# A change to a kernel

A Trainium2 kernel in Tile for eight cores. Each change is traced through the code before it is run; then its result is given, and at the end why.

## The inputs

From the reference program:

~~~python
kernel_name = 'mk_decoder_postln_d1_seqx_r8_4e7def'
~~~

The reference program's inputs, by name, type and shape, before any split over the cores:

~~~text
x: bfloat16 [128, 64, 128]
ctx_1024: bfloat16 [128, 64, 128]
L0_attn_Wq: bfloat16 [128, 128]
L0_attn_bq: bfloat16 [128]
L0_attn_Wk: bfloat16 [128, 128]
L0_attn_bk: bfloat16 [128]
L0_attn_Wv: bfloat16 [128, 128]
L0_attn_bv: bfloat16 [128]
L0_attn_Wg: bfloat16 [128, 128]
L0_attn_bg: bfloat16 [128]
L0_attn_Wo: bfloat16 [128, 128]
L0_attn_bo: bfloat16 [128]
L0_attn_gamma: bfloat16 [128]
L0_attn_beta: bfloat16 [128]
L0_xattn_wq_w: bfloat16 [128, 128]
L0_xattn_wq_b: bfloat16 [128]
L0_xattn_wk_w: bfloat16 [128, 128]
L0_xattn_wk_b: bfloat16 [128]
L0_xattn_wv_w: bfloat16 [128, 128]
L0_xattn_wv_b: bfloat16 [128]
L0_xattn_wo_w: bfloat16 [128, 128]
L0_xattn_wo_b: bfloat16 [128]
L0_ffn_w_qkv: bfloat16 [128, 384]
L0_ffn_w_o: bfloat16 [128, 128]
L0_ffn_g1: bfloat16 [128]
L0_ffn_b1: bfloat16 [128]
L0_ffn_wg: bfloat16 [128, 8]
L0_ffn_w1: bfloat16 [8, 128, 512]
L0_ffn_bb1: bfloat16 [8, 512]
L0_ffn_w2: bfloat16 [8, 512, 128]
L0_ffn_bb2: bfloat16 [8, 128]
L0_ffn_g2: bfloat16 [128]
L0_ffn_b2: bfloat16 [128]
~~~

## The kernel

This version passes the check below.

~~~python
import contextlib
import math
import ml_dtypes
import numpy as np
from concourse import mybir
BF = mybir.dt.bfloat16
F32 = mybir.dt.float32
ACTF = mybir.ActivationFunctionType
ALU = mybir.AluOpType
AX = mybir.AxisListType
NT = 1024
RS8 = 1.0 / math.sqrt(8.0)
ET_ = mybir.EngineType
MANUAL = None
NS = 4
FLAGT = 0.9999
GSETS = [(0, 1, 2), (3,)]
L1ACT = (0, 1)
W = NT // NS
NB = 16 // NS
NTI = 8 // NS
NG = 4 // NS
OFFS = [0, 4, 8, 12]
LNEXP = "natural_log_exp_and_others"
GELU = "gelu_apprx_tanh_and_others"
def input_shard_spec():
    ax = ("core_a", "core_b", "hbm")
    return {"x": (ax, None, None), "ctx_1024": (ax, None, None)}
def tables():
    p = np.arange(128)
    q = np.arange(64)
    ident = np.eye(128)
    cen = np.eye(128) - 1.0 / 128
    ones = np.full((128, 128), 1.0 / 128)
    cmask = (q[None, :] >= (p % 64)[:, None]).astype(np.float64)
    cb = np.concatenate([ident, cen, ones, cmask], axis=1).astype(ml_dtypes.bfloat16)
    pm = ((p[:, None] % 32) // 16 == np.arange(2)[None, :]).astype(np.float64)
    par = ((p[:, None] % 16) // 8 == np.arange(2)[None, :]).astype(np.float64)
    d = q[None, :] - (p % 64)[:, None]
    ret = np.where(d >= 0, np.power(0.99, np.maximum(d, 0)) * RS8, 0.0)
    eps = np.full((128, 1), 1e-5)
    cf = np.concatenate([pm, par, ret, eps, np.eye(128), np.where(d >= 0, 0.0, -1e30)], axis=1).astype(np.float32)
    return cb, cf
def kernel(tc, ins, outs):
    nc = tc.nc
    cb_np, cf_np = tables()
    cb_d = nc.inline_tensor(cb_np, name="cb_tab")
    cf_d = nc.inline_tensor(cf_np, name="cf_tab")
    V, S, T, G, SP = nc.vector, nc.scalar, nc.tensor, nc.gpsimd, nc.sync
    with (
        tc.sbuf_pool(name="const", bufs=1) as cp,
        tc.sbuf_pool(name="act", bufs=1) as ap_,
        tc.sbuf_pool(name="work", bufs=2) as wp,
    ):
        def after(inst, earlier):
            for e in earlier:
                tc.add_manual_dep(inst, e.name, mybir.DependencyInfo(mybir.DependencyClass.NoSync, mybir.DependencyReason.DATA), reason="order")
        acts = []
        def table(name):
            i = S.preload_act_table_set(name)
            after(getattr(i, "ins", i), acts)
            acts.clear()
            return getattr(i, "ins", i)
        def actq(**kw):
            i = S.activation(**kw)
            acts.append(getattr(i, "ins", i))
            return acts[-1]
        S.preload_act_table_set("sigmoid_and_others")
        xin = ap_.tile([128, 8, 128], BF, name="xin")
        cin = ap_.tile([128, 8, 128], BF, name="cin")
        cb = cp.tile([128, cb_np.shape[1]], BF, name="cb")
        cf = cp.tile([128, cf_np.shape[1]], F32, name="cf")
        xv = ins["x"].rearrange("b s d -> (b s) d").rearrange("(t p) d -> p t d", p=128)
        cv = ins["ctx_1024"].rearrange("b s d -> (b s) d").rearrange("(t p) d -> p t d", p=128)
        def wload(eng, key, shape=None, src=None, name=None):
            a = ins[key]
            t = cp.tile(shape or list(a.shape), BF, name=name or key)
            eng.dma_start(out=t[:], in_=src if src is not None else a[:, :])
            return t
        vec1 = ["L0_attn_bg", "L0_attn_bk", "L0_attn_bq"]
        vec2 = ["L0_attn_gamma", "L0_attn_beta", "L0_attn_bo", "L0_xattn_wq_b", "L0_xattn_wk_b", "L0_xattn_wv_b", "L0_xattn_wo_b", "L0_ffn_g1", "L0_ffn_b1"]
        rows1 = cp.tile([32, 128], BF, name="rows1")
        rows2 = cp.tile([32, 128], BF, name="rows2")
        SP.dma_start(out=xin[:, 0:4, :], in_=xv[:, 0:4, :])
        S.dma_start(out=cb[:], in_=cb_d[:, :])
        SP.dma_start(out=xin[:, 4:8, :], in_=xv[:, 4:8, :])
        wk = wload(S, "L0_attn_Wk")
        wq = wload(SP, "L0_attn_Wq")
        S.dma_start(out=cf[:], in_=cf_d[:, :])
        wv = wload(SP, "L0_attn_Wv")
        wg = wload(S, "L0_attn_Wg")
        for i, v in enumerate(vec1):
            G.dma_start(out=rows1[i:i + 1, :], in_=ins[v].rearrange("(o d) -> o d", o=1))
        bvb = cp.tile([128, 128], BF, name="bvb")
        S.dma_start(out=bvb[:], in_=ins["L0_attn_bv"][:].partition_broadcast(128))
        x_wk = wload(SP, "L0_xattn_wk_w")
        x_wv = wload(SP, "L0_xattn_wv_w")
        SP.dma_start(out=cin[:], in_=cv)
        wo = wload(SP, "L0_attn_Wo")
        x_wq = wload(SP, "L0_xattn_wq_w")
        x_wo = wload(SP, "L0_xattn_wo_w")
        for i, v in enumerate(vec2):
            G.dma_start(out=rows2[i:i + 1, :], in_=ins[v].rearrange("(o d) -> o d", o=1))
        f_qkv = wload(SP, "L0_ffn_w_qkv")
        f_wo = wload(SP, "L0_ffn_w_o")
        f_wg = wload(SP, "L0_ffn_wg")
        f_bb2 = wload(SP, "L0_ffn_bb2")
        f_bb1 = wload(SP, "L0_ffn_bb1")
        w1 = wload(SP, "L0_ffn_w1", [128, 8, 512], ins["L0_ffn_w1"].rearrange("e d f -> d e f"))
        w2 = wload(SP, "L0_ffn_w2", [128, 8, 4, 128], ins["L0_ffn_w2"].rearrange("e (p c) d -> p e c d", c=4))
        g2b = cp.tile([128, 128], BF, name="g2b")
        b2b = cp.tile([128, 128], BF, name="b2b")
        for t, k in ((g2b, "L0_ffn_g2"), (b2b, "L0_ffn_b2")):
            SP.dma_start(out=t[:], in_=ins[k][:].partition_broadcast(128))
        ID = cb[:, 0:128]
        CEN = cb[:, 128:256]
        ONE = cb[:, 256:384]
        MSK = cb[:, 384:448]
        PAR = [cf[:, 2 + j:3 + j] for j in range(2)]
        RET = cf[:, 4:68]
        EPS = cf[:, 68:69]
        IDF = cf[:, 69:197]
        neg = cf[:, 197:261]
        vx1 = ap_.tile([128, 16, 8, 32], BF, name="vx1")
        vx2 = ap_.tile([128, 16, 8, 18], BF, name="vx2")
        vx3 = ap_.tile([128, 16, 8, 18], BF, name="vx3")
        V.memset(vx1[:], 0.0)
        for v in (vx2, vx3):
            V.memset(v[:], 0.0)
            for h2 in range(2):
                G.memset(v[64 * h2:64 * h2 + 64, :, :, 9 * h2 + 8:9 * h2 + 9], 1.0)
        mhalf = cp.tile([128, 8], F32, name="mhalf")
        V.memset(mhalf[:], -0.5)
        psum = tc.psum_pool(name="psA", bufs=3)
        pp = psum.__enter__()
        def mi(n=512, dt=F32):
            return pp.tile([128, n], dt, name="mi", tag="mi", bufs=3)
        zcall = pp.tile([128, NT], F32, name="zcall", tag="zcall", bufs=1)
        def zct(st):
            return zcall[:, st * W:(st + 1) * W]
        def sc():
            return pp.tile([128, 512], F32, name="sc", tag="sc", bufs=3)
        def big(name):
            return ap_.tile([128, NT], BF, name=name)
        xT, cT, qT, oT, x1T, x2T, gT, nT, hT = [
            big(n) for n in ("xT", "cT", "qT", "oT", "x1T", "x2T", "gT", "nT", "hT")]
        qm = ap_.tile([128, 2, NT], BF, name="qm")
        kp, k2p = [ap_.tile([128, 16, 2, 64], BF, name=n) for n in ("kp", "k2p")]
        pT = ap_.tile([128, 4, 4, 4, 2, 64], BF, name="pT")
        osb = ap_.tile([128, 8, 128], BF, name="osb")
        rall = ap_.tile([128, 8, 32], F32, name="rall")
        cols1 = cp.tile([128, 32], F32, name="cols1")
        cols2 = cp.tile([128, 32], F32, name="cols2")
        colsb = cp.tile([128, 2, 32], BF, name="colsb")
        mb = cp.tile([128, 2], F32, name="mb")
        bb1c = cp.tile([128, 4, 8], F32, name="bb1c")
        pmw = cp.tile([128, 2, W], BF, name="pmw")
        V.tensor_copy(out=pmw[:], in_=cf[:, 0:2].unsqueeze(2).to_broadcast([128, 2, W]))
        cbias = cp.tile([128, 2], F32, name="cbias")
        woc = cp.tile([128, 128], BF, name="woc")
        fwoc = cp.tile([128, 128], BF, name="fwoc")
        xw = {n: cp.tile([128, 128], BF, name="xw" + n) for n in "qkvo"}
        def col(v):
            if v in vec1:
                i = vec1.index(v)
                return cols1[:, i:i + 1]
            i = vec2.index(v)
            return cols2[:, i:i + 1]
        def colb(v):
            if v in vec1:
                i = vec1.index(v)
                return colsb[:, 0, i:i + 1]
            i = vec2.index(v)
            return colsb[:, 1, i:i + 1]
        def hs(st):
            return slice(st * W, st * W + W)
        def h5(hf):
            return slice(hf * 512, hf * 512 + 512)
        def transpose_in(src, dst, st, ev):
            pt = mi(1024, BF)
            for t in range(NTI):
                T.transpose(pt[:, t * 128:(t + 1) * 128], src[:, st * NTI + t, :], ID)
            ev(dst[:, hs(st)], pt[:, 0:W])
        def vcopy(o, i):
            V.tensor_copy(out=o, in_=i)
        def scopy(o, i):
            S.activation(out=o, in_=i, func=ACTF.Copy)
        def proj(lhsT, rhsT, st):
            pt = mi()
            T.matmul(pt[:, 0:W], lhsT=lhsT, rhs=rhsT[:, hs(st)], start=True, stop=True)
            return pt[:, 0:W]
        def vadd(dst, pt, st, bias):
            if bias is None:
                V.tensor_copy(out=dst[:, hs(st)], in_=pt)
            else:
                V.tensor_scalar(out=dst[:, hs(st)], in0=pt, scalar1=bias, scalar2=None, op0=ALU.add)
        marks = {}
        def kpar(dst, pt, st, bias, dve=False):
            o = dst[:, st * NB:st * NB + NB, :, :]
            pv = pt.rearrange("p (b k) -> p b k", b=NB)
            if bias is None:
                S.activation(out=o[:, :, 0, :], in_=pv, func=ACTF.Copy, scale=PAR[0])
                V.tensor_scalar(out=o[:, :, 1, :], in0=pv, scalar1=PAR[1], scalar2=None, op0=ALU.mult)
            elif dve:
                for h2 in range(2):
                    V.tensor_scalar(out=o[:, :, h2, :], in0=pv, scalar1=bias[0], scalar2=PAR[h2], op0=ALU.add, op1=ALU.mult)
            else:
                S.activation(out=o[:, :, 0, :], in_=pv, func=ACTF.Identity, scale=PAR[0], bias=bias[1])
                V.tensor_scalar(out=o[:, :, 1, :], in0=pv, scalar1=bias[0], scalar2=PAR[1], op0=ALU.add, op1=ALU.mult)
        def qmask(st):
            i = V.tensor_tensor(out=qm[:, :, hs(st)], in0=qT[:, hs(st)].unsqueeze(1).to_broadcast([128, 2, W]), in1=pmw[:], op=ALU.mult)
            marks.setdefault(f"qm{st}", getattr(i, "ins", i))
        def vproj(srcT, wvt, st, g4, bias=None):
            pt = mi()
            pv = pt[:, 0:256].rearrange("p (b a e) -> p b a e", b=4, e=8)
            wr = wvt.rearrange("p (a h e) -> p a h e", h=2, e=8)
            for h2 in range(2):
                o = pv[64 * h2:64 * h2 + 64]
                if bias is not None:
                    br = bias.rearrange("p (a h e) -> p a h e", h=2, e=8)
                    T.matmul(o, lhsT=ONE[:, 0:64], rhs=br[:, :, h2, :].unsqueeze(1).to_broadcast([128, 4, 8, 8]),
                             start=True, stop=False, tile_position=(0, 64 * h2))
                for bi in range(4):
                    b = g4 * 4 + bi
                    T.matmul(o[:, bi], lhsT=srcT[:, b * 64:b * 64 + 64], rhs=wr[:, :, h2, :],
                             start=bias is None, stop=bias is None or bi == 3, tile_position=(0, 64 * h2))
            return pv
        def vevac(pv, vx, g4, w, engs):
            for h2 in range(2):
                r = slice(64 * h2, 64 * h2 + 64)
                engs[h2](vx[r, g4 * 4:g4 * 4 + 4, :, h2 * w:h2 * w + 8], pv[r])
        def groups(st):
            return range(st * NG, st * NG + NG)
        def scores(kp_, g4, gs):
            pts = [sc() for _ in gs]
            for bi in range(4):
                b = g4 * 4 + bi
                for pt, g in zip(pts, gs):
                    r = slice(32 * g, 32 * g + 32)
                    T.matmul(pt[:, bi * 128:(bi + 1) * 128], lhsT=kp_[r, b, :, :], rhs=qm[r, :, b * 64:b * 64 + 64],
                             start=True, stop=True, tile_position=(32 * g, 0))
            return [(g, pt[:].rearrange("p (x q) -> p x q", q=64)) for pt, g in zip(pts, gs)]
        def pdst(g4, g):
            return pT[:, g4, g].rearrange("p b j q -> p (b j) q")
        def plhs(b, pr_):
            return pT[:, b // 4, pr_ // 2, b % 4, pr_ % 2, :]
        def ln_tail(zc, bias, dst, st):
            sq = wp.tile([128, W], BF, name=f"sq{st}")
            if bias is None:
                S.activation(out=sq[:], in_=zc, func=ACTF.Square)
            else:
                S.activation(out=sq[:], in_=zc, func=ACTF.Square, bias=bias)
            yield
            pv = mi()
            T.matmul(pv[:, 0:W], lhsT=ONE, rhs=sq[:], start=True, stop=True)
            lnv = wp.tile([128, W], F32, name=f"lnv{st}")
            S.activation(out=lnv[:], in_=pv[:, 0:W], func=ACTF.Ln, bias=EPS)
            yield
            rs = wp.tile([128, W], F32, name=f"rs{st}")
            actq(out=rs[:], in_=lnv[:], func=ACTF.Exp, scale=-0.5)
            yield
            if bias is None:
                V.tensor_tensor(out=dst[:, hs(st)], in0=zc, in1=rs[:], op=ALU.mult)
            else:
                V.scalar_tensor_tensor(out=dst[:, hs(st)], in0=zc, scalar=bias, in1=rs[:], op0=ALU.add, op1=ALU.mult)
            yield
        def prep1():
            pr = mi(1024, BF)
            T.transpose(pr[:, 0:len(vec1)], rows1[0:len(vec1), :], ID[0:len(vec1), 0:len(vec1)])
            V.tensor_copy(out=cols1[:, 0:len(vec1)], in_=pr[:, 0:len(vec1)])
            V.tensor_copy(out=colsb[:, 0, 0:len(vec1)], in_=pr[:, 0:len(vec1)])
            V.tensor_scalar(out=mb[:, 0:1], in0=col("L0_attn_bk"), scalar1=PAR[0], scalar2=None, op0=ALU.mult)
        def prep_k():
            for nm, src in (("k", x_wk), ("v", x_wv)):
                pt = mi()
                T.matmul(pt[:, 0:128], lhsT=src[:], rhs=ID, start=True, stop=True)
                S.activation(out=xw[nm][:], in_=pt[:, 0:128], func=ACTF.Copy)
            pr = mi(1024, BF)
            T.transpose(pr[:, 0:len(vec2)], rows2[0:len(vec2), :], ID[0:len(vec2), 0:len(vec2)])
            V.tensor_copy(out=cols2[:, 0:len(vec2)], in_=pr[:, 0:len(vec2)])
            V.tensor_copy(out=colsb[:, 1, 0:len(vec2)], in_=pr[:, 0:len(vec2)])
            V.tensor_scalar(out=mb[:, 1:2], in0=col("L0_xattn_wk_b"), scalar1=PAR[0], scalar2=None, op0=ALU.mult)
        def center(src, dst, behind):
            sm = cp.tile([128, 1], F32, name="sm", tag="sm", bufs=2)
            i = V.tensor_reduce(out=sm[:], in_=src[:], axis=AX.X, op=ALU.add)
            after(getattr(i, "ins", i), [marks[behind]])
            V.tensor_scalar(out=sm[:], in0=sm[:], scalar1=1.0 / 128, scalar2=None, op0=ALU.mult)
            V.tensor_scalar(out=dst[:], in0=src[:], scalar1=sm[:], scalar2=None, op0=ALU.subtract)
        def prep_o():
            center(wo, woc, "qm0")
            pt = mi()
            T.matmul(pt[:, 0:1], lhsT=CEN, rhs=colb("L0_attn_bo"), start=True, stop=True)
            V.tensor_copy(out=cbias[:, 0:1], in_=pt[:, 0:1])
        def prep_q():
            pt = mi()
            T.matmul(pt[:, 0:128], lhsT=x_wq[:], rhs=ID, start=True, stop=True)
            S.activation(out=xw["q"][:], in_=pt[:, 0:128], func=ACTF.Copy)
            pt = mi()
            T.matmul(pt[:, 0:128], lhsT=x_wo[:], rhs=CEN, start=True, stop=True)
            S.activation(out=xw["o"][:], in_=pt[:, 0:128], func=ACTF.Copy)
            pt = mi()
            T.matmul(pt[:, 0:1], lhsT=CEN, rhs=colb("L0_xattn_wo_b"), start=True, stop=False)
            T.matmul(pt[:, 0:1], lhsT=xw["o"][:], rhs=colb("L0_xattn_wv_b"), start=False, stop=True)
            V.tensor_copy(out=cbias[:, 1:2], in_=pt[:, 0:1])
        def prep_f():
            center(f_wo, fwoc, "qm1")
            pr = mi(1024, BF)
            for c in range(4):
                T.transpose(pr[:, c * 8:c * 8 + 8], f_bb1[0:8, c::4], ID[0:8, 0:8])
            V.tensor_copy(out=bb1c[:], in_=pr[:, 0:32].rearrange("p (c e) -> p c e", c=4))
        def stage_gate(st):
            pt = proj(wg[:], xT, st)
            actq(out=gT[:, hs(st)], in_=pt, func=ACTF.Sigmoid, bias=col("L0_attn_bg"))
        def ctx_kv(st):
            transpose_in(cin, cT, st, vcopy)
            kpar(k2p, proj(xw["k"][:], cT, st), st, (col("L0_xattn_wk_b"), mb[:, 1:2]))
            yield
            for g4 in groups(st):
                vevac(vproj(cT, xw["v"][:], st, g4), vx2, g4, 9, (scopy, vcopy))
                yield
        def softmax_pv(vx, st, rbase):
            for tp in range(NTI // 2):
                po = mi()
                pov = po[:, 0:288].rearrange("p (t a w) -> p t a w", t=2, a=8)
                for ti in range(2):
                    t = st * NTI + tp * 2 + ti
                    for bb in range(2):
                        b = 2 * t + bb
                        for pr_ in range(8):
                            T.matmul(pov[64 * bb:64 * bb + 64, ti, pr_, :], lhsT=plhs(b, pr_),
                                     rhs=vx[:, b, pr_, :], start=True, stop=True, tile_position=(0, 64 * bb))
                pw = po[:, 0:288].rearrange("p (x w) -> p x w", w=9)
                t0 = st * NTI + tp * 2
                r = rall[:, rbase + t0 // 2, :]
                V.reciprocal(out=r, in_=pw[:, :, 8])
                V.tensor_tensor(out=osb[:, t0:t0 + 2, :].rearrange("p t (h e) -> p (t h) e", e=8),
                                in0=pw[:, :, 0:8], in1=r.unsqueeze(2).to_broadcast([128, 32, 8]), op=ALU.mult)
                yield
            pt = mi(1024, BF)
            for ti in range(NTI):
                T.transpose(pt[:, ti * 128:(ti + 1) * 128], osb[:, st * NTI + ti, :], ID)
            V.tensor_copy(out=oT[:, hs(st)], in_=pt[:, 0:W])
            yield
        def attn_softmax(kp_, vx, st, rbase, causal):
            for g4 in groups(st):
                for gs in GSETS:
                    for g, pt in scores(kp_, g4, gs):
                        o = pdst(g4, g)
                        S.activation(out=o, in_=pt, func=ACTF.Exp, scale=RS8)
                        if causal:
                            (G if g == 0 else V).tensor_tensor(out=o, in0=o, in1=MSK.unsqueeze(1).to_broadcast([128, 8, 64]), op=ALU.mult)
                        yield
            yield from softmax_pv(vx, st, rbase)
        def attn_safe(kp_, vx, st, rbase, causal):
            for g4 in groups(st):
                for g in range(4):
                    ((_, pt),) = scores(kp_, g4, [g])
                    raw = wp.tile([128, 8, 64], F32, name="raw", bufs=1)
                    if causal:
                        V.tensor_tensor(out=raw[:], in0=pt, in1=neg.unsqueeze(1).to_broadcast([128, 8, 64]), op=ALU.add)
                    else:
                        V.tensor_copy(out=raw[:], in_=pt)
                    for bi in range(4):
                        ptt = mi()
                        T.transpose(ptt[:, 0:128], raw[:, 2 * bi:2 * bi + 2, :].rearrange("p x q -> p (x q)"), IDF)
                        mx = wp.tile([128, 2], F32, name="mx", bufs=1)
                        V.tensor_reduce(out=mx[:], in_=ptt[:, 0:128].rearrange("p (h k) -> p h k", h=2), axis=AX.X, op=ALU.max)
                        V.tensor_scalar(out=mx[:], in0=mx[:], scalar1=-RS8, scalar2=None, op0=ALU.mult)
                        pq = wp.tile([128, 128], BF, name="pq", bufs=1)
                        for h2 in range(2):
                            S.activation(out=pq[:, h2 * 64:h2 * 64 + 64], in_=ptt[:, h2 * 64:h2 * 64 + 64], func=ACTF.Exp,
                                         scale=RS8, bias=mx[:, h2:h2 + 1])
                        pb = mi(1024, BF)
                        T.transpose(pb[:, 0:128], pq[:], ID)
                        V.tensor_copy(out=pdst(g4, g)[:, 2 * bi:2 * bi + 2, :], in_=pb[:, 0:128].rearrange("p (x q) -> p x q", x=2))
                    yield
            yield from softmax_pv(vx, st, rbase)
        def stream(st):
            kpar(kp, proj(wk[:], xT, st), st, (col("L0_attn_bk"), mb[:, 0:1]), dve=st == 0)
            vadd(qT, proj(wq[:], xT, st), st, col("L0_attn_bq"))
            yield
            qmask(st)
            for g4 in groups(st):
                vevac(vproj(xT, wv[:], st, g4, bvb[:]), vx1, g4, 8, (scopy, scopy))
            yield
            for g4 in groups(st):
                for gs in GSETS:
                    for g, pt in scores(kp, g4, gs):
                        o = pdst(g4, g)
                        mk = RET.unsqueeze(1).to_broadcast([128, 8, 64])
                        if g in L1ACT:
                            tmp = wp.tile([128, 8, 64], BF, name=f"sraw{st}")
                            S.activation(out=tmp[:], in_=pt, func=ACTF.Copy)
                            G.tensor_tensor(out=o, in0=tmp[:], in1=mk, op=ALU.mult)
                        else:
                            V.tensor_tensor(out=o, in0=pt, in1=mk, op=ALU.mult)
                        yield
            po = mi()
            vf = vx1[:].rearrange("p b (a r) w -> p b a (r w)", r=2)
            for bi in range(NB):
                b = st * NB + bi
                for par in range(2):
                    for a in range(4):
                        T.matmul(po[32 * a:32 * a + 32, bi * 64:bi * 64 + 64], lhsT=vf[:, b, a, 16 * par:16 * par + 32],
                                 rhs=plhs(b, 2 * a + par), start=(par == 0), stop=(par == 1),
                                 tile_position=(0, 32 * a))
            S.activation(out=oT[:, hs(st)], in_=po[:, 0:W], func=ACTF.Copy)
            yield
            zc = zct(st)
            T.matmul(zc, lhsT=CEN, rhs=oT[:, hs(st)], start=True, stop=True)
            yield from ln_tail(zc, None, nT, st)
            V.tensor_scalar(out=nT[:, hs(st)], in0=nT[:, hs(st)], scalar1=col("L0_attn_gamma"), scalar2=col("L0_attn_beta"),
                            op0=ALU.mult, op1=ALU.add)
            V.tensor_tensor(out=nT[:, hs(st)], in0=nT[:, hs(st)], in1=gT[:, hs(st)], op=ALU.mult)
            zc = zct(st)
            T.matmul(zc, lhsT=CEN, rhs=xT[:, hs(st)], start=True, stop=False)
            T.matmul(zc, lhsT=woc[:], rhs=nT[:, hs(st)], start=False, stop=True)
            yield
            yield from ln_tail(zc, cbias[:, 0:1], x1T, st)
            yield from layer2(st, attn_softmax)
            yield from layer3(st, attn_softmax)
        def layer2(st, attn):
            vadd(qT, proj(xw["q"][:], x1T, st), st, col("L0_xattn_wq_b"))
            qmask(st)
            yield
            yield from attn(k2p, vx2, st, 0, False)
            zc = zct(st)
            T.matmul(zc, lhsT=CEN, rhs=x1T[:, hs(st)], start=True, stop=False)
            T.matmul(zc, lhsT=xw["o"][:], rhs=oT[:, hs(st)], start=False, stop=True)
            yield
            yield from ln_tail(zc, cbias[:, 1:2], x2T, st)
        def layer3(st, attn):
            kpar(kp, proj(f_qkv[:, 128:256], x2T, st), st, None)
            vadd(qT, proj(f_qkv[:, 0:128], x2T, st), st, None)
            yield
            qmask(st)
            for g4 in groups(st):
                vevac(vproj(x2T, f_qkv[:, 256:384], st, g4), vx3, g4, 9, (scopy, vcopy))
            yield
            yield from attn(kp, vx3, st, 4, True)
            zc = zct(st)
            T.matmul(zc, lhsT=CEN, rhs=x2T[:, hs(st)], start=True, stop=False)
            T.matmul(zc, lhsT=fwoc[:], rhs=oT[:, hs(st)], start=False, stop=True)
            yield
            yield from ln_tail(zc, None, nT, st)
            V.tensor_scalar(out=hT[:, hs(st)], in0=nT[:, hs(st)], scalar1=col("L0_ffn_g1"), scalar2=col("L0_ffn_b1"),
                            op0=ALU.mult, op1=ALU.add)
            yield
        wr_ = ap_.tile([128, 8, 8], F32, name="wr")
        wT = ap_.tile([8, 8, 128], BF, name="wT")
        GR = [(0, 4), (4, 2), (6, 2)]
        def tcols(t8):
            t0, n = next(g for g in GR if g[0] <= t8 < g[0] + g[1])
            return slice(t0 * 128 + t8 - t0, (t0 + n) * 128, n)
        def router(st):
            pl = px.tile([128, 512], F32, name="pl", tag="px")
            plv = pl[:, 0:32].rearrange("p (t e) -> p t e", e=8)
            for t in range(4):
                T.matmul(plv[:, t, :], lhsT=hT[:, tcols(st * 4 + t)], rhs=f_wg[:], start=True, stop=True)
            lg = wp.tile([128, 4, 8], F32, name="lg")
            ex = wp.tile([128, 4, 8], F32, name="ex")
            mk = wp.tile([128, 4, 8], F32, name="mk")
            s8 = wp.tile([128, 4, 8], F32, name="s8")
            wrb = wp.tile([128, 4, 8], BF, name="wrb")
            sm = wp.tile([128, 4], F32, name="smr")
            s2 = wp.tile([128, 4], F32, name="s2r")
            bc = [128, 4, 8]
            V.tensor_copy(out=lg[:], in_=plv)
            for t in range(4):
                V.max(out=s8[:, t, :], in_=lg[:, t, :])
            V.tensor_tensor(out=mk[:], in0=lg[:], in1=s8[:, :, 1:2].to_broadcast(bc), op=ALU.is_ge)
            V.tensor_tensor(out=ex[:], in0=lg[:], in1=s8[:, :, 0:1].to_broadcast(bc), op=ALU.is_ge)
            V.tensor_tensor(out=sm[:], in0=s8[:, :, 0], in1=s8[:, :, 1], op=ALU.subtract)
            after(actq(out=sm[:], in_=sm[:], func=ACTF.Tanh, scale=0.5), [tg])
            yield
            V.tensor_scalar(out=s2[:], in0=sm[:], scalar1=-0.5, scalar2=0.5, op0=ALU.mult, op1=ALU.add)
            V.tensor_tensor(out=mk[:], in0=mk[:], in1=s2[:].unsqueeze(2).to_broadcast(bc), op=ALU.mult)
            V.tensor_tensor(out=ex[:], in0=ex[:], in1=sm[:].unsqueeze(2).to_broadcast(bc), op=ALU.mult)
            w = wr_[:, st * 4:st * 4 + 4, :]
            V.tensor_tensor(out=w, in0=mk[:], in1=ex[:], op=ALU.add)
            V.tensor_copy(out=wrb[:], in_=w)
            pw8 = px.tile([128, 1024], BF, name="pw8", tag="px")
            for t in range(4):
                T.transpose(pw8[0:8, t * 128:(t + 1) * 128], wrb[:, t, :], ID)
            V.tensor_copy(out=wT[:, st * 4:st * 4 + 4, :], in_=pw8[0:8, 0:512].rearrange("p (t n) -> p t n", t=4))
            yield
        transpose_in(xin, xT, 0, vcopy)
        prep1()
        first = stream(0)
        next(first)
        transpose_in(xin, xT, 1, vcopy)
        stage_gate(0)
        transpose_in(xin, xT, 2, scopy)
        transpose_in(xin, xT, 3, scopy)
        for st in range(1, NS):
            stage_gate(st)
        table(LNEXP)
        def side():
            for _ in range(2 if NS == 4 else 6):
                yield
            prep_k()
            yield
            prep_o()
            yield
            yield from ctx_kv(0)
            prep_q()
            yield
            for st in range(1, NS):
                yield from ctx_kv(st)
            prep_f()
            yield
        gens = [(first if st == 0 else stream(st), OFFS[st]) for st in range(NS)] + [(side(), 0)]
        step = 0
        live = list(gens)
        with (tc.manual_schedule(engines=MANUAL) if MANUAL else contextlib.nullcontext()):
            while live:
                for item in list(live):
                    if step >= item[1] and next(item[0], "end") == "end":
                        live.remove(item)
                step += 1
        okt = wp.tile([128, 256], F32, name="okt", bufs=1)
        okm = wp.tile([128, 1], BF, name="okm", bufs=1)
        flag = wp.tile([1, 1], mybir.dt.int32, name="flag", bufs=1)
        rf = rall[:].rearrange("p a b -> p (a b)")
        V.tensor_scalar(out=okt[:], in0=rf, scalar1=2.0 ** -60, scalar2=None, op0=ALU.is_ge)
        V.scalar_tensor_tensor(out=okt[:], in0=rf, scalar=2.0 ** 60, in1=okt[:], op0=ALU.is_le, op1=ALU.mult)
        V.tensor_reduce(out=okm[:], in_=okt[:], axis=AX.X, op=ALU.min)
        pf = mi()
        T.matmul(pf[0:1, 0:1], lhsT=okm[:], rhs=ONE[:, 0:1], start=True, stop=True)
        V.tensor_scalar(out=flag[:], in0=pf[0:1, 0:1], scalar1=1.0, scalar2=FLAGT, op0=ALU.mult, op1=ALU.is_lt)
        bad = nc.values_load(flag[:], min_val=0, max_val=1)
        with tc.If(bad > 0, preferred_fallthrough_block=False):
            for st in range(NS):
                for layer in (layer2, layer3):
                    for _ in layer(st, attn_safe):
                        pass
        psum.__exit__(None, None, None)
        acc = ap_.tile([128, 8, 128], F32, name="acc")
        xb = ap_.tile([128, 8, 128], BF, name="xb")
        fin = ap_.tile([128, 8, 128], BF, name="fin")
        u = ap_.tile([128, 8, 128], F32, name="u")
        every = [ap_.tile([128, 8, n * 128], BF, name=f"every{i}") for i, (_, n) in enumerate(GR)]
        orow = outs[0].rearrange("b s d -> (b s) d").rearrange("(r n) d -> r n d", r=8)
        with (
            tc.psum_pool(name="psM", bufs=2, reuse_waits="tile") as pm,
            tc.psum_pool(name="psY", bufs=3, reuse_waits="tile") as py_,
            tc.psum_pool(name="psX", bufs=1, reuse_waits="tile") as px,
        ):
            tg = table(GELU)
            def base(st):
                pb = px.tile([128, 512], F32, name="pb", tag="px")
                for ti in range(4):
                    o = pb[:, ti * 128:(ti + 1) * 128]
                    T.matmul(o, lhsT=hT[:, tcols(st * 4 + ti)], rhs=ID, start=True, stop=False)
                    T.matmul(o, lhsT=wT[:, st * 4 + ti, :], rhs=f_bb2[:], start=False, stop=True)
                V.tensor_copy(out=acc[:, st * 4:st * 4 + 4, :], in_=pb[:].rearrange("p (t d) -> p t d", t=4))
            def xbase(st):
                pt = px.tile([128, 1024], BF, name="ptx", tag="px")
                for t in range(4):
                    T.transpose(pt[:, t * 128:(t + 1) * 128], x2T[:, tcols(st * 4 + t)], ID)
                V.tensor_tensor(out=xb[:, st * 4:st * 4 + 4, :], in0=pt[:, 0:512].rearrange("p (t d) -> p t d", t=4),
                                in1=b2b[:].unsqueeze(1).to_broadcast([128, 4, 128]), op=ALU.add)
            def mm1(e, c, lo, hi, h1):
                pt = pm.tile([128, 1024], F32, name="pm", tag="pm")
                for x in range(lo, hi, 512):
                    y = min(x + 512, hi)
                    T.matmul(pt[:, x - lo:y - lo], lhsT=w1[:, e, c::4], rhs=hT[:, x:y], start=True, stop=True)
                actq(out=h1[:, c, lo:hi], in_=pt[:, 0:hi - lo], func=ACTF.Gelu_apprx_tanh, bias=bb1c[:, c, e:e + 1])
                if e == 0:
                    after(acts[-1], [tg])
            def mm2(e, t8, h1, pyt, k):
                o = pyt[:, k * 128:(k + 1) * 128]
                for c in range(4):
                    T.matmul(o, lhsT=h1[:, c, tcols(t8)], rhs=w2[:, e, c, :], start=(c == 0), stop=(c == 3))
            def comb(e, t8, pyt, k):
                V.scalar_tensor_tensor(out=acc[:, t8, :], in0=pyt[:, k * 128:(k + 1) * 128], scalar=wr_[:, t8, e:e + 1],
                                       in1=acc[:, t8, :], op0=ALU.mult, op1=ALU.add)
            def pytile():
                return py_.tile([128, 512], F32, name="py", tag="py")
            st6 = ap_.tile([128, 8, 6], F32, name="st6")
            mv = ap_.tile([128, 2, 8, 2], F32, name="mv")
            rs = ap_.tile([128, 2, 8], F32, name="rs2")
            def stats(src, i, tl):
                for t in tl:
                    V.bn_stats(out=st6[:, t, :], in_=src[:, t, :])
                for t in tl:
                    V.bn_aggr(out=mv[:, i, t, :], in_=st6[:, t, :])
            def rstd(i, tl, act):
                sl = slice(tl[0], tl[-1] + 1)
                if act:
                    after(actq(out=rs[:, i, sl], in_=mv[:, i, sl, 1], func=ACTF.Ln, bias=EPS), [tl_])
                    S.activation(out=rs[:, i, sl], in_=rs[:, i, sl], func=ACTF.Exp, scale=-0.5)
                else:
                    G.tensor_scalar(out=rs[:, i, sl], in0=mv[:, i, sl, 1], scalar1=1e-5, scalar2=None, op0=ALU.add)
                    G.tensor_tensor(out=rs[:, i, sl], in0=rs[:, i, sl], in1=mhalf[:, sl], op=ALU.pow)
            def final(tl, act):
                stats(acc, 0, tl)
                rstd(0, tl, act)
                for t in tl:
                    V.scalar_tensor_tensor(out=u[:, t, :], in0=acc[:, t, :], scalar=mv[:, 0, t, 0:1], in1=g2b[:],
                                           op0=ALU.subtract, op1=ALU.mult)
                yield
                for t in tl:
                    V.scalar_tensor_tensor(out=u[:, t, :], in0=u[:, t, :], scalar=rs[:, 0, t:t + 1], in1=xb[:, t, :],
                                           op0=ALU.mult, op1=ALU.add)
                stats(u, 1, tl)
                rstd(1, tl, act)
                yield
                for t in tl:
                    V.tensor_scalar(out=fin[:, t, :], in0=u[:, t, :], scalar1=mv[:, 1, t, 0:1], scalar2=rs[:, 1, t:t + 1],
                                    op0=ALU.subtract, op1=ALU.mult)
                yield
            def send(g):
                t0, n = GR[g]
                ev = every[g]
                with tc.collective(replica_groups=[list(range(8))], shared_outs=[ev[:]], sems=1) as cc:
                    (recv,) = cc.sems
                    cc.remote_dma_broadcast_einops(ev[:], fin[:, t0:t0 + n, :].rearrange("p t d -> p (t d)"),
                                                   remote_sem=recv, repeat="R p f -> S p R f")
                    cc.wait_inc(recv, 16, acquire=[ev[:]])
                ov = orow[:, t0 * 128:(t0 + n) * 128, :].rearrange("r (p t) d -> p r (t d)", p=128)
                for i in range(2):
                    SP.dma_start(out=ov[:, i * 4:i * 4 + 4], in_=ev[:, i * 4:i * 4 + 4, :])
            units = [(e, 0, 1024) for e in range(5)] + [(e, 0, 512) for e in (5, 6, 7)] + [(e, 512, 1024) for e in (5, 6)] + [(7, 512, 768), (7, 768, 1024)]
            todo = []
            bg = []
            def pairs(e, lo, hi, h1):
                for t in range(lo // 128, hi // 128, 2):
                    yield e, t, h1
            def second(item):
                e, t, h1 = item
                pyt = py_.tile([128, 256], F32, name="py", tag="py")
                for k in range(2):
                    mm2(e, t + k, h1, pyt, k)
                for k in range(2):
                    comb(e, t + k, pyt, k)
            def background():
                for item in list(bg):
                    if next(item, "end") == "end":
                        bg.remove(item)
            def finish(g, act):
                t0, n = GR[g]
                yield from final(list(range(t0, t0 + n)), act)
                send(g)
                yield
            for ui, (e, lo, hi) in enumerate(units):
                h1 = wp.tile([128, 4, 1024], BF, name="h1", tag="h1", bufs=3)
                k = -(-len(todo) // 4)
                for c in range(4):
                    mm1(e, c, lo, hi, h1)
                    if ui == 0 and c == 2:
                        for hf in range(2):
                            for _ in router(hf):
                                pass
                            base(hf)
                    for item in todo[:k]:
                        second(item)
                    todo = todo[k:]
                    if ui == 8 and c == 1:
                        bg.append(finish(0, False))
                    background()
                todo = list(pairs(e, lo, hi, h1))
                if ui == 1:
                    xbase(0)
                    xbase(1)
            tl_ = table(LNEXP)
            for item in todo:
                second(item)
            bg.append(finish(1, True))
            bg.append(finish(2, True))
            while bg:
                background()
~~~

## The check

Each version is built for the chip and then run in the instruction-level simulator with its race detector on. The run must end, and the outputs must be finite and agree with the reference within bounds. A version can fail by a data race, a semaphore race, a deadlock, NaN or inf, wrong values, a read of memory that it has not written, or a refusal by the build. The simulator fills memory that was never written with NaN and refuses most reads of bytes that still belong to an earlier tile. Tile gives a tile its slot at its first write; tiles of one tag take their slots in the order in which the code first writes them, while other ready work may be reordered; a deadlock over slots is found when the kernel is built. The race detector takes semaphore waits and drains, with what follows from them, as order. Queue order serves between TensorE's matmuls and transposes, except in the row-tile case below; on another engine it does not order a compute instruction's write after an earlier compute instruction's read, whatever the distance. It also counts as data races, when nothing orders them, two engines on one PSUM bank and 32-partition quadrant, reads included; two matmuls from different row tiles of one tiling mode into one bank and quadrant; and two Pool instructions in which different Q7 cores both read or both write the same 16 partitions, the cores being counted from each operand's start partition. A wait on an engine's compute instruction covers its earlier compute instructions. Most reads of SBUF or PSUM bytes last written under another tensor's name are refused, padding included.

## Change 1, to the kernel above

~~~diff
--- before.py
+++ after.py
@@ -104,7 +104,6 @@
         f_qkv = wload(SP, "L0_ffn_w_qkv")
         f_wo = wload(SP, "L0_ffn_w_o")
         f_wg = wload(SP, "L0_ffn_wg")
-        f_bb2 = wload(SP, "L0_ffn_bb2")
         f_bb1 = wload(SP, "L0_ffn_bb1")
         w1 = wload(SP, "L0_ffn_w1", [128, 8, 512], ins["L0_ffn_w1"].rearrange("e d f -> d e f"))
         w2 = wload(SP, "L0_ffn_w2", [128, 8, 4, 128], ins["L0_ffn_w2"].rearrange("e (p c) d -> p e c d", c=4))
@@ -304,6 +303,9 @@
             V.tensor_copy(out=cbias[:, 1:2], in_=pt[:, 0:1])
         def prep_f():
             center(f_wo, fwoc, "qm1")
+            G.memset(wrb[:], 0.0)
+            G.memset(bb2p[:], 0.0)
+            SP.dma_start(out=bb2p[0:8, :], in_=ins["L0_ffn_bb2"][:, :])
             pr = mi(1024, BF)
             for c in range(4):
                 T.transpose(pr[:, c * 8:c * 8 + 8], f_bb1[0:8, c::4], ID[0:8, 0:8])
@@ -447,7 +449,9 @@
                             op0=ALU.mult, op1=ALU.add)
             yield
         wr_ = ap_.tile([128, 8, 8], F32, name="wr")
-        wT = ap_.tile([8, 8, 128], BF, name="wT")
+        wT = ap_.tile([128, 8, 128], BF, name="wT")
+        wrb = ap_.tile([128, 8, 128], BF, name="wrb")
+        bb2p = ap_.tile([128, 128], BF, name="bb2p")
         GR = [(0, 4), (4, 2), (6, 2)]
         def tcols(t8):
             t0, n = next(g for g in GR if g[0] <= t8 < g[0] + g[1])
@@ -461,7 +465,6 @@
             ex = wp.tile([128, 4, 8], F32, name="ex")
             mk = wp.tile([128, 4, 8], F32, name="mk")
             s8 = wp.tile([128, 4, 8], F32, name="s8")
-            wrb = wp.tile([128, 4, 8], BF, name="wrb")
             sm = wp.tile([128, 4], F32, name="smr")
             s2 = wp.tile([128, 4], F32, name="s2r")
             bc = [128, 4, 8]
@@ -478,11 +481,11 @@
             V.tensor_tensor(out=ex[:], in0=ex[:], in1=sm[:].unsqueeze(2).to_broadcast(bc), op=ALU.mult)
             w = wr_[:, st * 4:st * 4 + 4, :]
             V.tensor_tensor(out=w, in0=mk[:], in1=ex[:], op=ALU.add)
-            V.tensor_copy(out=wrb[:], in_=w)
+            V.tensor_copy(out=wrb[:, st * 4:st * 4 + 4, 0:8], in_=w)
             pw8 = px.tile([128, 1024], BF, name="pw8", tag="px")
             for t in range(4):
-                T.transpose(pw8[0:8, t * 128:(t + 1) * 128], wrb[:, t, :], ID)
-            V.tensor_copy(out=wT[:, st * 4:st * 4 + 4, :], in_=pw8[0:8, 0:512].rearrange("p (t n) -> p t n", t=4))
+                T.transpose(pw8[:, t * 128:(t + 1) * 128], wrb[:, st * 4 + t, :], ID)
+            V.tensor_copy(out=wT[:, st * 4:st * 4 + 4, :], in_=pw8[:, 0:512].rearrange("p (t n) -> p t n", t=4))
             yield
         transpose_in(xin, xT, 0, vcopy)
         prep1()
@@ -518,13 +521,18 @@
                     if step >= item[1] and next(item[0], "end") == "end":
                         live.remove(item)
                 step += 1
-        okt = wp.tile([128, 256], F32, name="okt", bufs=1)
+        okt = wp.tile([128, 2, 256], F32, name="okt", bufs=1)
         okm = wp.tile([128, 1], BF, name="okm", bufs=1)
         flag = wp.tile([1, 1], mybir.dt.int32, name="flag", bufs=1)
         rf = rall[:].rearrange("p a b -> p (a b)")
-        V.tensor_scalar(out=okt[:], in0=rf, scalar1=2.0 ** -60, scalar2=None, op0=ALU.is_ge)
-        V.scalar_tensor_tensor(out=okt[:], in0=rf, scalar=2.0 ** 60, in1=okt[:], op0=ALU.is_le, op1=ALU.mult)
-        V.tensor_reduce(out=okm[:], in_=okt[:], axis=AX.X, op=ALU.min)
+        mins = wp.tile([128, 2], F32, name="mins", bufs=1)
+        for k, (eng, lo, hi) in enumerate(((G, 0, 224), (V, 224, 256))):
+            a, b = okt[:, 0, lo:hi], okt[:, 1, lo:hi]
+            eng.tensor_scalar(out=a, in0=rf[:, lo:hi], scalar1=2.0 ** -60, scalar2=None, op0=ALU.is_ge)
+            eng.tensor_scalar(out=b, in0=rf[:, lo:hi], scalar1=2.0 ** 60, scalar2=None, op0=ALU.is_le)
+            eng.tensor_tensor(out=a, in0=a, in1=b, op=ALU.mult)
+            V.tensor_reduce(out=mins[:, k:k + 1], in_=a, axis=AX.X, op=ALU.min)
+        V.tensor_tensor(out=okm[:], in0=mins[:, 0:1], in1=mins[:, 1:2], op=ALU.mult)
         pf = mi()
         T.matmul(pf[0:1, 0:1], lhsT=okm[:], rhs=ONE[:, 0:1], start=True, stop=True)
         V.tensor_scalar(out=flag[:], in0=pf[0:1, 0:1], scalar1=1.0, scalar2=FLAGT, op0=ALU.mult, op1=ALU.is_lt)
@@ -552,7 +560,7 @@
                 for ti in range(4):
                     o = pb[:, ti * 128:(ti + 1) * 128]
                     T.matmul(o, lhsT=hT[:, tcols(st * 4 + ti)], rhs=ID, start=True, stop=False)
-                    T.matmul(o, lhsT=wT[:, st * 4 + ti, :], rhs=f_bb2[:], start=False, stop=True)
+                    T.matmul(o, lhsT=wT[:, st * 4 + ti, :], rhs=bb2p[:], start=False, stop=True)
                 V.tensor_copy(out=acc[:, st * 4:st * 4 + 4, :], in_=pb[:].rearrange("p (t d) -> p t d", t=4))
             def xbase(st):
                 pt = px.tile([128, 1024], BF, name="ptx", tag="px")
@@ -585,9 +593,15 @@
                     V.bn_stats(out=st6[:, t, :], in_=src[:, t, :])
                 for t in tl:
                     V.bn_aggr(out=mv[:, i, t, :], in_=st6[:, t, :])
+            pre = []
+            def lnexp():
+                if not pre:
+                    pre.append(table(LNEXP))
+                return pre[0]
             def rstd(i, tl, act):
                 sl = slice(tl[0], tl[-1] + 1)
                 if act:
+                    tl_ = lnexp()
                     after(actq(out=rs[:, i, sl], in_=mv[:, i, sl, 1], func=ACTF.Ln, bias=EPS), [tl_])
                     S.activation(out=rs[:, i, sl], in_=rs[:, i, sl], func=ACTF.Exp, scale=-0.5)
                 else:
@@ -607,7 +621,7 @@
                 rstd(1, tl, act)
                 yield
                 for t in tl:
-                    V.tensor_scalar(out=fin[:, t, :], in0=u[:, t, :], scalar1=mv[:, 1, t, 0:1], scalar2=rs[:, 1, t:t + 1],
+                    (V if act else G).tensor_scalar(out=fin[:, t, :], in0=u[:, t, :], scalar1=mv[:, 1, t, 0:1], scalar2=rs[:, 1, t:t + 1],
                                     op0=ALU.subtract, op1=ALU.mult)
                 yield
             def send(g):
@@ -656,17 +670,17 @@
                     for item in todo[:k]:
                         second(item)
                     todo = todo[k:]
-                    if ui == 8 and c == 1:
+                    if c == 1 and (e, lo) == (5, 512):
                         bg.append(finish(0, False))
                     background()
                 todo = list(pairs(e, lo, hi, h1))
                 if ui == 1:
                     xbase(0)
                     xbase(1)
-            tl_ = table(LNEXP)
+            bg.append(finish(1, True))
+            background()
             for item in todo:
                 second(item)
-            bg.append(finish(1, True))
             bg.append(finish(2, True))
             while bg:
                 background()
~~~

### Trace

1. The diff, hunk by hunk.
 - The `f_bb2` load is dropped from the SP queue.
 - `prep_f` gains two Pool memsets, on `wrb` and `bb2p`, and an SP DMA into `bb2p[0:8, :]`.
 - `wT` grows from 8 to 128 partitions. `wrb` [128,8,128] and `bb2p` [128,128] become `ap_` tiles.
 - The router's local `wrb` goes. The copy now writes `wrb[:, st*4:st*4+4, 0:8]`, the transposes are 128x128, and `pw8` is evacuated on all partitions.
 - `okt` becomes [128,2,256]. The range test is split into columns 0:224 on Pool and 224:256 on Vector, with a new tile `mins`.
 - `base` contracts over `bb2p` with K=128.
 - `lnexp()` builds the table load lazily, and `rstd` takes it from there.
 - The last step of `final` goes to Pool when `act` is false.
 - The trigger of `finish(0)` is written by unit, and `finish(1)` starts before the last `second`.

2. Removed load: does anything still name `f_bb2`? Its only use was `rhs=f_bb2[:]` in `base`, which is now `bb2p[:]`. The other loads do not refer to it.

3. Names in `prep_f`: are `wrb` and `bb2p` bound when it runs? They are assigned beside `wr_`, before the first `stream(0)` and before `side()` is stepped. `prep_f` is the last item of `side()`, so the closure finds them. `router` no longer assigns `wrb`, so the name there is the outer tile, not an unbound local.

4. `bb2p` bytes. `G.memset(bb2p[:], 0.0)` writes 128 partitions of 256 bytes, then `SP.dma_start(out=bb2p[0:8, :], ...)` rewrites rows 0 to 7. Could the memset land after the DMA? Both are accesses to one tile in program order, and Tile puts a semaphore wait on that write-after-write. The source is bf16 as it was for the old `wload` into a BF tile, so there is no cast on a hardware-generated DMA. The SP queue holds only output DMAs after it, so its wait blocks nothing that the memset needs.

5. `wrb` bytes. The memset covers all 8 x 128 columns. `router(0)` writes slices 0 to 3, columns 0:8, and `router(1)` slices 4 to 7. The transpose of `wrb[:, st * 4 + t, :]` reads 128 columns, of which 8:128 are the zeros from the memset under the same name. `prep_f` is traced once, before the routers, so no later clear wipes the weights.

6. Transposes and `wT`. For t=0 the output is `pw8[:, 0:128]`, for t=3 `pw8[:, 384:512]`. The tile is 1024 bf16, or 2048 bytes, which is one bank. The input is [128,128], the identity is [128,128], the output is bf16 like the input, and the runs are even and aligned, which the Trainium skill's PSUM page requires for transposed 2-byte elements to land in place. The copy reads `pw8[:, 0:512]`, all just written, and fills four slices of `wT`. Partitions 8 to 127 of `wT` are zero.

7. `base`. Each `o` gets a `start=True` matmul with `hT`, then `start=False` with `wT` (K=128) against `bb2p` (K=128). Rows 8 to 127 are 0 times 0, so the sum equals the old K=8 product. Could stale NaN enter? Both operands are wholly written, by steps 4 to 6. Both matmuls now use the full row tile, and group after group is issued in order, so clearing bits for the next column range harms no open group.

8. Range check. `rall` rows 0 to 3 come from layer 2 (`rbase` 0) and 4 to 7 from layer 3 (`rbase` 4), so `rf` columns 0 to 255 are written. For k=0 Pool writes `okt[:,0,0:224]` and `okt[:,1,0:224]`, multiplies in place, and Vector reduces to `mins[:,0:1]`. For k=1 Vector does columns 224:256 into `mins[:,1:2]`. The column ranges are disjoint, and every cross-engine read is a tile dependency that Tile turns into a wait. All operands are in SBUF, so Pool's lack of PSUM access does not matter, and they start at partition 0, so each Q7 core keeps its own 16 partitions. The product of two 0/1 minima equals the old minimum. `okm` is exact in bf16, and 128 times 1/128 gives 1, above `FLAGT`.

9. Loop variables there: `a`, `b`, `k`, `lo`, `hi`, `eng` are rebound at kernel scope. Do inner functions read them free? `vproj`, `scores`, `softmax_pv` and `stream` assign their own `b`; `mm1`, `mm2`, `comb` and `pairs` take theirs as arguments. None is captured.

10. Pool's `fin`. `u` F32, pointer scalars `mv` and `rs` both F32 and [128,1], output `fin` bf16; all SBUF. `u` comes from Vector, `mv` from Vector, and `rs` from Pool. These are tile dependencies, and only group 0 (tiles 0 to 3) takes this path. `send(0)` reads `fin[:, 0:4]` after it, again tracked.

11. Trigger of `finish(0)`. Units 0 to 4 are full, 5 to 7 are (5..7, 0, 512), and unit 8 is (5, 512, 1024). `(e, lo) == (5, 512)` is met at ui=8 only. Two items are pending from unit 7, with k=1; at c=0 t=0 is done, at c=1 t=2, before the append. Tiles 0 to 3 are complete.

12. Early `finish(1)`. Unit 10 is (7, 512, 768), whose one item, t=4, is executed at c=0 of unit 11. After the loop `todo` holds only (7, 6). `finish(1)` works on tiles 4 and 5, which have all eight experts. Its first step touches `acc`, `st6`, `mv`, `rs` and `u` slices 4 and 5, while the pending `second` touches `acc` 6 and 7. `finish(2)` is still appended after that `second`.

13. Table load. Does it come before a Gelu? `lnexp()` first runs in that `background()`, after unit 11's four `mm1` calls, so `acts` holds every Gelu and `after(..., acts)` ties the load behind them. The Ln gets an edge from the load, and the Exp reads the Ln's result. `finish(2)` receives the same `pre[0]`; no second load and no later Gelu follow. `finish(0)` uses `act=False` and never asks for it.

14. Slots and collectives. `finish` takes no PSUM tile, so the `py` and `px` orders are unchanged. `finish(0)` has finished long before, having four steps from ui=8, and `send(1)` still precedes `send(2)`.

15. Space. `wT` already cost 2048 bytes per partition. `wrb` adds 2048 less the two small old buffers, `okt` adds 1024, `mins` is small, and `bb2p` replaces `f_bb2`. The growth is about 3 KiB over a rough total near 180 KiB, against about 208 KiB.

16. Weighing. The riskiest access is the wide read of `wrb` and `bb2p`, whose padding must be zero under its own name; `G.memset(wrb[:], 0.0)` and `G.memset(bb2p[:], 0.0)` close it. The early table load is closed by `after` over `acts`. A remaining doubt is the builder's acceptance of comparisons on Pool, on which the Trainium skill does not say. The forecast is a pass.

Verdict before the run: it passes the check (chance of passing: 85 in 100).

### Result

The version passed the check.

## Why change 1 passed

A near version deadlocked:

~~~text
concourse.bass_interp.DeadlockException: Deadlock detected!
Core 0, ins I-4319, InstActivation from kernel.py::65 deadlocked waiting for instruction I-4320, InstLoadActFuncSet from kernel.py::60 to start in instruction I-4319
Core 0, ins I-4320, InstLoadActFuncSet from kernel.py::60 deadlocked waiting for instruction I-4319, InstActivation from kernel.py::65 to start in instruction I-4320
Core 0, ins I-4321, InstActivation from kernel.py::607 deadlocked waiting for instruction I-4319, InstActivation from kernel.py::65 to complete in instruction I-4321
[cut]
~~~

From that version to this one:

~~~diff
--- before.py
+++ after.py
@@ -304,8 +304,6 @@
         def prep_f():
             center(f_wo, fwoc, "qm1")
-            i = G.memset(wrb[:], 0.0)
-            after(getattr(i, "ins", i), [marks["qm0"]])
-            i = G.memset(bb2p[:], 0.0)
-            after(getattr(i, "ins", i), [marks["qm0"]])
+            G.memset(wrb[:], 0.0)
+            G.memset(bb2p[:], 0.0)
             SP.dma_start(out=bb2p[0:8, :], in_=ins["L0_ffn_bb2"][:, :])
             pr = mi(1024, BF)
@@ -604,5 +602,6 @@
                 sl = slice(tl[0], tl[-1] + 1)
                 if act:
-                    after(actq(out=rs[:, i, sl], in_=mv[:, i, sl, 1], func=ACTF.Ln, bias=EPS), [lnexp()])
+                    tl_ = lnexp()
+                    after(actq(out=rs[:, i, sl], in_=mv[:, i, sl, 1], func=ACTF.Ln, bias=EPS), [tl_])
                     S.activation(out=rs[:, i, sl], in_=rs[:, i, sl], func=ACTF.Exp, scale=-0.5)
                 else:
@@ -674,6 +673,4 @@
                     if c == 1 and (e, lo) == (5, 512):
                         bg.append(finish(0, False))
-                    if c == 1 and lo == 768:
-                        bg.append(finish(1, True))
                     background()
                 todo = list(pairs(e, lo, hi, h1))
@@ -681,4 +678,6 @@
                     xbase(0)
                     xbase(1)
+            bg.append(finish(1, True))
+            background()
             for item in todo:
                 second(item)
~~~

The place that could most easily have broken is the order of two calls in `rstd`. `actq` appends each activation to `acts`, and `table` makes its load follow everything in `acts`. Here `tl_ = lnexp()` runs first, so the load follows the Tanh and Gelu activations already listed and `acts.clear()` empties the list. Only then is the Ln created and tied behind the load. Later calls of `lnexp` find `pre` filled and build no second load.

The near version wrote `after(actq(...), [lnexp()])`. Python evaluates arguments left to right, so the first such Ln was already in `acts` when `table(LNEXP)` ran. The load was made to follow the Ln, and `after` then made the Ln follow the load. The message prints both edges: I-4319, an InstActivation, waits for I-4320, an InstLoadActFuncSet, to start, and I-4320 waits for I-4319. I-4321, likely the Exp that reads the Ln's result, waits for I-4319 to complete. The deciding rule, that an instruction must not be in the list its own predecessor is ordered behind, comes from the code; the message shows the cycle. In the kernel before the change, `tl_ = table(LNEXP)` stood ahead of every `finish` with `act` true, which protected it. The cycle on a chip: not run.

The trace in hindsight. The forecast was right. Step 13 came nearest: it placed the load behind every Gelu and the Ln behind the load. It did not ask whether that Ln could itself be in `acts` when `table` ran, which is the point `tl_ = lnexp()` decides. Step 16 named the padding of `wrb` and `bb2p` as the riskiest access, and cleared the load with "`after` over `acts`", which in the near version made one of the cycle's two edges. The pass settles, for the builder and simulator, step 16's doubt over comparisons on Pool. Step 15's rough total near 180 KiB was an estimate without shown sums.

To carry over. When a helper that orders an instruction behind a running list becomes lazy, check that it is called before the instruction to be ordered after it joins that list, argument evaluation order included.
